# A change to a kernel

A Trainium2 kernel in raw Bass for eight cores. Each change is traced through the code before it is run; then its result is given, and at the end why.

## The inputs

From the reference program:

~~~python
kernel_name = 'mk_prb_d1_jaxref_1024_598236'
def setup_inputs(seed: int = 0):
    np.random.seed(seed)
    _w = jnp.asarray
    def _L0_attn_setup():
        import jax, jax.numpy as jnp
        import numpy as np
        D = 1024
        key = jax.random.key(seed)
        ks = jax.random.split(key, 7)
        s = D ** (-0.5)
        return {'x': jax.random.normal(ks[0], (8, 2048, D), dtype=jnp.float32), 'Wq': jax.random.normal(ks[1], (D, D), dtype=jnp.float32) * s, 'bq': jax.random.normal(ks[2], (D,), dtype=jnp.float32) * 0.01, 'Wk': jax.random.normal(ks[3], (D, D), dtype=jnp.float32) * s, 'bk': jax.random.normal(ks[4], (D,), dtype=jnp.float32) * 0.01, 'Wv': jax.random.normal(ks[5], (D, D), dtype=jnp.float32) * s, 'bv': jax.random.normal(ks[6], (D,), dtype=jnp.float32) * 0.01}
    _L0_attn_in = _L0_attn_setup()
    def _L0_ffn_setup():
        import jax, jax.numpy as jnp
        import numpy as np
        B, S, H, E = (2, 8192, 1024, 8)
        SCALE = 0.5
        key = jax.random.key(seed)
        k1, k2 = jax.random.split(key)
        x = jax.random.normal(k1, (B, S, H), dtype=jnp.float32)
        gate_w = jax.random.normal(k2, (E, H), dtype=jnp.float32) * 0.02
        coeff = SCALE * (1.0 + 0.05 * jnp.arange(E, dtype=jnp.float32))
        expert_w = coeff[:, None, None] * jnp.eye(H, dtype=jnp.float32)
        return {'x': x, 'gate_w': gate_w, 'expert_w': expert_w}
    _L0_ffn_in = _L0_ffn_setup()
    _d = {
        "L0_attn_x": _L0_attn_in["x"],
        "L0_attn_Wq": _L0_attn_in["Wq"],
        "L0_attn_bq": _L0_attn_in["bq"],
        "L0_attn_Wk": _L0_attn_in["Wk"],
        "L0_attn_bk": _L0_attn_in["bk"],
        "L0_attn_Wv": _L0_attn_in["Wv"],
        "L0_attn_bv": _L0_attn_in["bv"],
        "L0_ffn_gate_w": _L0_ffn_in["gate_w"],
        "L0_ffn_expert_w": _L0_ffn_in["expert_w"],
    }
    _x0 = _d["L0_attn_x"]
    _d["L0_attn_x"] = jax.random.normal(jax.random.fold_in(jax.random.key(seed), 1), (8, 4096, 1024), dtype=_x0.dtype)
    del _x0
    return _d
~~~

## The kernel

This version passes the check below. Parts that the changes do not touch are left out, as marked.

~~~python
import contextlib
import numpy as np
import ml_dtypes
import concourse.bass as bass
import concourse.mybir as mybir
from concourse.bass_utils import run_bass_kernel_spmd
F32 = mybir.dt.float32
BF16 = mybir.dt.bfloat16
U32 = mybir.dt.uint32
U8 = mybir.dt.uint8
Act = mybir.ActivationFunctionType
Alu = mybir.AluOpType
AX = mybir.AxisListType.X
S = 4096
D = 1024
E = 8
NT = S // 128
NB = S // 256
NP = 16 * NB
LEAD = 20
NX = 39
C0 = 106
R0 = 90
ROUTE_AT = {R0 + s: k for k, s in enumerate((0, 3, 4, 5, 6, 7, 8, 11))}
PRE = 8
G0 = -LEAD
def half(n):
    return 2 * C0 + 1 + 27 * n // 4
def units_before(c):
    if c <= 0:
        return PRE + max(0, c - G0) * 5 // 8
    return min(4 * NT, units_before(0) + c * 5 // 4)
def early(i):
    return i % 2 == 0 and 12 <= i
T_AT = {half(n): n for n in range(NX)}
H0_AT = {half(n) + 2: n for n in range(NX)}
H1_AT = {half(n) + 4: n for n in range(NX)}
BASE_AT = {c + 1: u // 4 for c in range(G0, NP)
           for u in range(units_before(c), units_before(c + 1)) if u % 4 == 3}
BASE_AT[-LEAD] = 1
LAST = max(NP, half(NX - 1) // 2 + 6)
GROUPS = [(i,) for i in range(4)] + [(i, i + 1) for i in range(4, NT, 2)]
STAT_AFTER = {0: 4, 2: 5, 3: 6, 4: 7}
STAT_AFTER.update({i: i // 2 + 5 for i in range(6, NT - 6, 2)})
def sub_step(b, k):
    return 16 * b + (-3, -2, -1)[k] if k < 3 else 16 * b + 2 * k - 5
SUB_AT = {sub_step(b, k): 8 * b + k for b in range(NB) for k in range(8)}
def build_nc():
    nc = bass.Bass("TRN2", target_bir_lowering=False, dynamic_dma_scratch_size=4096)
    def ext(name, shape, dt=F32):
        return nc.dram_tensor(name, shape, dt, kind="ExternalInput").ap()
    x_h = ext("x", [S, D])
    wq_h = ext("wq", [D, D])
    wk_h = ext("wk", [D, D])
    wv_h = ext("wvT", [D, D])
    ew_h = ext("ewp", [E * 256, 4096])
    gw_h = ext("gwb", [128, E * D])
    bqc_h = ext("bqc", [128, 8])
    bkc_h = ext("bkc", [128, 8])
    bvb_h = ext("bvb", [128, D])
    idm_h = ext("idm", [128, 128])
    idmb_h = ext("idmb", [128, 128], BF16)
    rc_h = ext("rc", [128, 288])
    tri_h = ext("tri", [128, 256], BF16)
    zb_h = ext("zb", [128, D], BF16)
    zf_h = ext("zf", [128, D])
    out_h = nc.dram_tensor("out", [S + 128, D], F32, kind="ExternalOutput").ap()
    s_Q = nc.dram_tensor("s_Q", [NB, 128, 2048], BF16, kind="Internal").ap()
    s_xnb = nc.dram_tensor("s_xnb", [S + 128, D], BF16, kind="Internal").ap()
    s_W = nc.dram_tensor("s_W", [E * 256, 4096], BF16, kind="Internal").ap()
    base = 4224
    RB = base + 131072
    def at(name, shape, dt, off):
        return nc.alloc_sbuf_tensor_at(name, shape, dt, offset=off)
    V = at("V", [128, NT * D], BF16, base)
    xnT = at("xnT", [128, NT * D], BF16, base + 65536)
    ring = at("ring", [128, LEAD * 512], F32, RB)
    Qb = at("Qb", [128, 2 * 2048], BF16, RB + 40960)
    run = at("run", [128, 512], F32, RB + 49152)
    acc = at("acc", [128, 512], F32, RB + 51200)
    stag = at("stag", [128, 2 * D], F32, RB + 53248)
    ZB = RB + 61440
    Wv = at("Wv", [128, 8 * D], BF16, RB)
    Wq = at("Wq", [128, 8 * D], BF16, RB + 16384)
    Wk = at("Wk", [128, 8 * D], BF16, RB + 32768)
    Mt = at("Mt", [128, 8 * D], BF16, RB)
    Qst = at("Qst", [128, 2 * 4096], BF16, RB + 16384)
    xin = at("xin", [128, 6 * D], F32, RB + 49152)
    xnb = at("xnb", [128, 4 * D], BF16, RB + 73728)
    bvb = at("bvb_s", [128, D], F32, ZB + 20480)
    gx = at("gx", [128, D], F32, ZB + 24576)
    g0x = at("g0x", [128, D], F32, RB + 43008)
    px1 = at("px1", [128, 3 * D], F32, RB + 49152)
    G1 = at("G1", [128, 3 * D], F32, ZB)
    G2 = at("G2", [128, 4 * D], F32, ZB + 12288)
    px = at("px", [128, 3 * D], F32, ZB)
    rc = at("rc_s", [128, 288], F32, ZB)
    tri = at("tri_s", [128, 256], BF16, ZB + 1152)
    mxr = at("mxr", [128, 32], F32, ZB + 1664)
    keyr = at("keyr", [128, 256], F32, ZB + 1792)
    kmr = at("kmr", [128, 32], F32, ZB + 2816)
    ohr = at("ohr", [128, 256], BF16, ZB + 2944)
    cpr = at("cpr", [128, 512], F32, ZB + 3456)
    Fr = at("Fr", [128, 256], F32, ZB + 5504)
    exr = at("exr", [128, 256], F32, ZB + 6528)
    r8 = at("r8", [128, 40], F32, ZB + 7552)
    cmr = at("cmr", [128, 256], F32, ZB + 7712)
    ofr = at("ofr", [128, 256], F32, ZB + 8736)
    posr = at("posr", [128, 32], F32, ZB + 9760)
    ttr = at("ttr", [128, 32], F32, ZB + 9888)
    rr = at("rr", [128, 32], F32, ZB + 10016)
    t39 = at("t39", [128, 4 * 39 + 4], F32, ZB + 10144)
    T1r = at("T1r", [128, 32 * 39], BF16, ZB + 10784)
    Bvr = at("Bvr", [128, 32 * 78], BF16, ZB + 13280)
    Ar = at("Ar", [128, 32 * 128], BF16, ZB + 18272)
    We = at("We", [128, 8 * D], BF16, ZB)
    xg = at("xg", [128, D], BF16, ZB + 16384)
    xgT = at("xgT", [128, D], BF16, ZB + 18432)
    ye = at("ye", [128, 2 * D], F32, ZB + 20480)
    fin = at("fin", [128, 2 * D], F32, ZB)
    SB = ZB + 28672
    ident = at("ident", [128, 128], F32, SB)
    identb = at("identb", [128, 128], BF16, SB + 512)
    logit = at("logit", [128, 256], F32, SB + 768)
    mv = at("mv", [128, 64], F32, SB + 1792)
    cq = at("cq", [128, 32], F32, SB + 1792)
    nmean = at("nmean", [128, 32], F32, SB + 2048)
    rstd = at("rstd", [128, 32], F32, SB + 2176)
    nmr = at("nmr", [128, 32], F32, SB + 2304)
    rs1 = at("rs1", [128, 32], F32, SB + 2432)
    perm = at("perm", [128, 39], U32, SB + 2048)
    widx = at("widx", [128, 78], U32, SB + 2208)
    cst = at("cst_s", [128, 8], F32, SB + 2560)
    vb = at("vb", [128, 9], F32, SB + 2592)
    bqc = at("bqc_s", [128, 8], F32, SB + 2656)
    bkc = at("bkc_s", [128, 8], F32, SB + 2688)
    bb = at("bb", [128, 16], BF16, SB + 2720)
    ub = at("ub", [128, 8], BF16, SB + 2752)
    mx = at("mx", [128, 2], F32, SB + 2784)
    linv = at("linv", [128, 2], F32, SB + 2816)
    gsum = at("gsum", [128, 4], F32, SB + 2848)
    lnv = at("lnv", [128, 2], F32, SB + 2880)
    st6 = at("st6", [128, 48], F32, SB + 2912)
    dump = at("dump", [128, D], U8, SB + 2912)
    V3 = V[:].rearrange("p (t f) -> p t f", t=NT)
    xnT4 = xnT[:].rearrange("p (t c s) -> p t c s", t=NT, c=8)
    Qb4 = Qb[:].rearrange("p (a c q) -> p a c q", a=2, c=8)
    ringP = ring[:].bitcast(BF16)
    EPS, ZERO, ONE = cst[:, 0:1], cst[:, 1:2], cst[:, 2:3]
    bqb, bkb = bb[:, 0:8], bb[:, 8:16]
    nc.const_aps.register(F32, 0.0, ZERO)
    nc.const_aps.register(F32, 1e-5, EPS)
    def slot(j):
        o = 512 * (j % LEAD)
        return ring[:, o:o + 512]
    def ptile(c, t, q):
        o = 1024 * (c % LEAD) + 256 * t + 128 * q
        return ringP[:, o:o + 128]
    with contextlib.ExitStack() as es:
        def sem(name):
            return es.enter_context(nc.semaphore(name))
        pO = [es.enter_context(nc.psum_tensor(f"pO{q}", [128, D], F32)) for q in range(2)]
        pS = es.enter_context(nc.psum_tensor("pS", [128, D], F32))
        pM = es.enter_context(nc.psum_tensor("pM", [128, 512], F32))
        pE = es.enter_context(nc.psum_tensor("pE", [128, 512], F32))
        pMb = pM[:].bitcast(BF16)
        pEb = pE[:].bitcast(BF16)
        ld_c = sem("ld_c")
        ld_id = sem("ld_id")
        ld_bv = sem("ld_bv")
        ld_z = sem("ld_z")
        ld_x = [sem(f"ld_x{p}") for p in range(6)]
        ld_wv = [sem(f"ld_wv{p}") for p in range(8)]
        ld_wqk = sem("ld_wqk")
        v_cst = sem("v_cst")
        v_pre = sem("v_pre")
        v_stat = sem("v_stat")
        a_rstd = sem("a_rstd")
        p_nmr = sem("p_nmr")
        a_xnb = sem("a_xnb")
# ... lines 181 to 195 left out
        a_cq = sem("a_cq")
        t_Q = sem("t_Q")
        a_Q = sem("a_Q")
        st_Q = [sem(f"st_Q{p}") for p in range(2)]
        ld_g1 = sem("ld_g1")
        ld_px = [sem(f"ld_px{p}") for p in range(3)]
        v_pd = sem("v_pd")
        ld_g2 = sem("ld_g2")
        ld_g7 = sem("ld_g7")
        v_g2 = sem("v_g2")
        ld_rx = [sem(f"ld_rx{p}") for p in range(3)]
        v_rd = sem("v_rd")
        p_rs1 = sem("p_rs1")
        a_base = sem("a_base")
        st_base = [sem(f"st_base{p}") for p in range(3)]
        ld_Qb = [sem(f"ld_Qb{p}") for p in range(2)]
        t_S = sem("t_S")
        a_S = sem("a_S")
        v_max = sem("v_max")
        v_fold = sem("v_fold")
        t_mT = sem("t_mT")
        v_mx = sem("v_mx")
        t_mB = sem("t_mB")
        v_sub = sem("v_sub")
        a_P = sem("a_P")
        t_PV = sem("t_PV")
        t_last = sem("t_last")
        ld_fin = sem("ld_fin")
        v_fin = sem("v_fin")
        st_fin = sem("st_fin")
        p_add = sem("p_add")
        p_sum = sem("p_sum")
        p_fold = sem("p_fold")
        t_l = sem("t_l")
        v_l = sem("v_l")
        a_O = sem("a_O")
        st_out = sem("st_out")
        cw = sem("cw")
        ld_rc = sem("ld_rc")
        v_oh = sem("v_oh")
        t_cnt = sem("t_cnt")
        v_inv = sem("v_inv")
        t_inv = sem("t_inv")
        v_perm = sem("v_perm")
        ld_w = [sem(f"ld_w{h}") for h in range(2)]
        ld_xg = sem("ld_xg")
        t_xT = sem("t_xT")
        a_xT = sem("a_xT")
        t_H = sem("t_H")
        a_y = sem("a_y")
        st_y = [sem(f"st_y{p}") for p in range(2)]
        blk = es.enter_context(nc.Block("main"))
        @blk.sync
        def _(sy):
            def load_x(i):
                p = i % 6
                sy.dma_start(xin[:, p * D:(p + 1) * D],
                             x_h[i * 128:(i + 1) * 128, :]).then_inc(ld_x[p], 16)
            def g_row(e):
                return gw_h[:, e * D:(e + 1) * D]
            load_x(0)
            sy.dma_start(identb[:], idmb_h).then_inc(ld_id, 16)
            load_x(1)
            load_x(2)
            load_x(3)
            sy.wait_ge(ld_wv[5], 16)
            load_x(4)
            sy.dma_start(bvb[:], bvb_h).then_inc(ld_bv, 16)
            load_x(5)
            sy.dma_start(bqc[:], bqc_h).then_inc(ld_c, 16)
            sy.dma_start(bkc[:], bkc_h).then_inc(ld_c, 16)
            sy.dma_start(ident[:], idm_h).then_inc(ld_c, 16)
            def x_used(i):
                sy.wait_ge(a_xnb, i + 1)
                if early(i):
                    sy.wait_ge(v_x, (i - 12) // 2 + 1)
            def store_xn(i):
                p = i % 4
                sy.dma_start(s_xnb[i * 128:(i + 1) * 128, :],
                             xnb[:, p * D:(p + 1) * D]).then_inc(st_xnb[p], 16)
            for i in range(NT - 6):
                x_used(i)
                load_x(i + 6)
                store_xn(i)
                if i == 5:
                    sy.dma_start(gx[:], g_row(1)).then_inc(ld_gx, 16)
                    sy.dma_start(g0x[:], g_row(0)).then_inc(ld_gx, 16)
            def load_px(i):
                p = (i + 2) % 3
                if i >= 3:
                    sy.wait_ge(v_pd, i - 2)
                sy.dma_start(px1[:, p * D:(p + 1) * D],
                             x_h[i * 128:(i + 1) * 128, :]).then_inc(ld_px[p], 16)
            for i in (26, 27, 28, 29):
                x_used(i)
                store_xn(i)
            load_px(0)
            for k, e in ((2, 0), (0, 2), (1, 3)):
                sy.dma_start(G1[:, k * D:(k + 1) * D], g_row(e)).then_inc(ld_g1, 16)
            x_used(30)
            load_px(1)
            store_xn(30)
            x_used(31)
            store_xn(31)
            for i in range(2, NT):
                load_px(i)
            sy.dma_start(s_xnb[S:S + 128, :], zb_h).then_inc(ld_z, 16)
            sy.dma_start(out_h[S:S + 128, :], zf_h).then_inc(ld_z, 16)
            def load_rx(i):
                p = i % 3
                if i >= 3:
                    sy.wait_ge(st_base[p], 16 * (i // 3))
                sy.dma_start(px[:, p * D:(p + 1) * D],
                             x_h[i * 128:(i + 1) * 128, :]).then_inc(ld_rx[p], 16)
            sy.wait_ge(v_pd, NT)
            sy.dma_start(G2[:, 3 * D:4 * D], g_row(7)).then_inc(ld_g7, 16)
            load_rx(0)
            load_rx(1)
            sy.wait_ge(v_g2, 1)
            load_rx(2)
            for i in range(NT):
                p = i % 3
                sy.wait_ge(a_base, i + 1)
                sy.dma_start(out_h[i * 128:(i + 1) * 128, :],
                             px[:, p * D:(p + 1) * D]).then_inc(st_base[p], 16)
                if i + 3 < NT:
                    load_rx(i + 3)
            for p in range(3):
                sy.wait_ge(st_base[p], 16 * ((NT + 2 - p) // 3))
            sy.dma_start(rc[:], rc_h).then_inc(ld_rc, 16)
            sy.dma_start(tri[:], tri_h).then_inc(ld_rc, 16)
            sy.wait_ge(ld_z, 32)
            sy.wait_ge(t_H, 2 * NX)
            for p in range(2):
                sy.wait_ge(st_y[p], 16 * ((NX + 1 - p) // 2))
            for q in range(2):
                sy.dma_start(fin[:, q * D:(q + 1) * D],
                             out_h[S - 256 + q * 128:S - 128 + q * 128, :]).then_inc(ld_fin, 16)
            for q in range(2):
                sy.wait_ge(v_fin, q + 1)
                sy.dma_start(out_h[S - 256 + q * 128:S - 128 + q * 128, :],
                             fin[:, q * D:(q + 1) * D]).then_inc(st_fin, 16)
            sy.wait_ge(st_fin, 32)
        @blk.gpsimd
        def _(g):
            def load_wqk(n):
                wt, wh = (Wq, wq_h) if n < 8 else (Wk, wk_h)
                k = n % 8
                g.dma_start(wt[:, k * D:(k + 1) * D],
                            wh[k * 128:(k + 1) * 128, :]).then_inc(ld_wqk, 16)
            g.wait_ge(ld_x[0], 16)
            for k in range(8):
                g.dma_start(Wv[:, k * D:(k + 1) * D],
                            wv_h[k * 128:(k + 1) * 128, :]).then_inc(ld_wv[k], 16)
            for k, ts in enumerate(GROUPS):
                if k < 4:
                    continue
                g.wait_ge(a_rstd, k + 1)
                cs = slice(ts[0], ts[-1] + 1)
                g.tensor_tensor(nmr[:, cs], nmean[:, cs], rstd[:, cs],
                                op=Alu.mult).then_inc(p_nmr, 1)
                if k >= 5:
                    load_wqk(k - 5)
                if k >= 15:
                    if k == 15:
                        g.wait_ge(v_gx, 1)
                    load_wqk(k - 2)
            g.tensor_scalar(rs1[:], rstd[:], 1.0, 1.0, op0=Alu.mult,
                            op1=Alu.add).then_inc(p_rs1, 1)
            def cast_w(n):
                r = slice(64 * n, 64 * n + 64)
                g.dma_start(s_W[r, :].rearrange("r (k f) -> (r k) f", f=D),
                            ew_h[r, :].rearrange("r (k f) -> (r k) f", f=D)
                            ).then_inc(cw, 16)
            adds = 0
            def psum(G):
                nonlocal adds
                g.wait_ge(a_P, G + 1)
                o = 1024 * ((2 * G) % LEAD)
                P0, P1 = ringP[:, o:o + 512], ringP[:, o + 1024:o + 1536]
                if G % 8 == 0:
                    if G >= 8:
                        g.wait_ge(t_l, G // 8)
                    g.tensor_tensor(acc[:], P0, P1, op=Alu.add).then_inc(p_sum, 1)
                else:
                    g.wait_ge(p_sum, G)
                    g.tensor_tensor(acc[:], acc[:], P0, op=Alu.add).then_inc(p_add, 1)
                    adds += 1
                    g.wait_ge(p_add, adds)
                    g.tensor_tensor(acc[:], acc[:], P1, op=Alu.add).then_inc(p_sum, 1)
                if G % 8 == 7:
                    g.wait_ge(p_sum, G + 1)
                    g.tensor_tensor(acc[:, 0:256], acc[:, 0:256], acc[:, 256:512],
# ... lines 389 to 391 left out
            def all_scattered():
                if scattered >= 1:
                    g.wait_ge(st_y[0], 16 * ((scattered + 1) // 2))
                if scattered >= 2:
                    g.wait_ge(st_y[1], 16 * (scattered // 2))
            def add_out(b, q):
                i = 2 * b + q
                g.wait_ge(a_O, i + 1)
                g.wait_ge(st_base[i % 3], 16 * (i // 3 + 1))
                g.dma_start(out_h[i * 128:(i + 1) * 128, :], stag[:, q * D:(q + 1) * D],
                            accum_op=Alu.add).then_inc(st_out, 16)
            def gather_w(n, h):
                if n >= 1:
                    g.wait_ge(t_H, 2 * (n - 1) + h + 1)
                g.indirect_dma_start(
                    We[:, h * 4096:(h + 1) * 4096], None,
                    s_W, bass.IndirectOffsetOnAxis(widx[:, 2 * n + h:2 * n + h + 1], 0)
                ).then_inc(ld_w[h], 16)
            def gather_x(n):
                if n >= 1:
                    g.wait_ge(t_xT, n)
                g.indirect_dma_start(
                    xg[:], None, s_xnb, bass.IndirectOffsetOnAxis(perm[:, n:n + 1], 0)
                ).then_inc(ld_xg, 16)
            def scatter_y(n):
                g.wait_ge(a_y, 2 * n + 2)
                g.wait_ge(st_out, 16 * added)
                all_scattered()
                g.indirect_dma_start(
                    out_h, bass.IndirectOffsetOnAxis(perm[:, n:n + 1], 0),
                    ye[:, (n % 2) * D:(n % 2 + 1) * D], None,
                    compute_op=Alu.add).then_inc(st_y[n % 2], 16)
            pending = []
            for c in range(-LEAD, LAST + 1):
                G = (c + 3) // 2
                if c % 2 == 1 and 0 <= G < 8 * NB and G % 8 > 1:
                    psum(G)
                if c % 16 == 15 and 0 <= (c + 1) // 2 < 8 * NB:
                    psum((c + 1) // 2)
                if c % 16 == 0 and 0 <= c < NP:
                    psum(c // 2 + 1)
                n = (c + 18) // 3
                if c % 3 == 0 and 0 <= n < 32:
                    cast_w(n)
                if c == R0 + 12:
                    g.wait_ge(v_perm, 1)
                    for p in range(4):
                        g.wait_ge(st_xnb[p], 16 * 8)
                    g.wait_ge(ld_z, 32)
                    gather_x(0)
                    g.wait_ge(v_perm, 2)
                    g.wait_ge(cw, 16 * 32)
                    gather_w(0, 0)
                    gather_w(0, 1)
                    for p in range(3):
                        g.wait_ge(st_base[p], 16 * ((NT + 2 - p) // 3))
                if c % 16 == 0 and 16 <= c < NP:
                    pending.append(c // 16 - 1)
                due = pending and not C0 <= c <= half(NX - 1) // 2
                for h in (2 * c - 1, 2 * c):
                    if h in T_AT and T_AT[h] + 1 < NX:
                        gather_x(T_AT[h] + 1)
                    if h in H0_AT and H0_AT[h] + 1 < NX:
                        gather_w(H0_AT[h] + 1, 0)
                        due = pending
                    if h in H1_AT and H1_AT[h] + 1 < NX:
                        gather_w(H1_AT[h] + 1, 1)
                if due:
                    b = pending.pop()
                    all_scattered()
                    add_out(b, 0)
                    add_out(b, 1)
                    added += 2
                for h in (2 * c - 2, 2 * c - 1):
                    if h in H1_AT:
                        scatter_y(H1_AT[h])
                        scattered += 1
            g.wait_ge(st_out, 32 * (NB - 1))
            g.wait_ge(st_y[0], 16 * 20)
            g.wait_ge(st_y[1], 16 * 19)
        @blk.vector
        def _(v):
            v.memset(cst[:, 0:1], 1e-5)
            v.memset(cst[:, 1:2], 0.0).then_inc(v_cst, 1)
            v.memset(ONE, 1.0)
            v.memset(logit[:], 0.0)
            def stat(k):
                ts = GROUPS[k]
                for i in ts:
                    p = i % 6
                    v.wait_ge(ld_x[p], 16 * (i // 6 + 1))
                    if i >= 4:
                        v.drain()
                    for h in range(2):
                        o = (i % 4) * 12 + 6 * h
                        v.bn_stats(st6[:, o:o + 6],
                                   xin[:, p * D + h * 512:p * D + (h + 1) * 512])
                v.drain()
                for i in ts:
                    o = (i % 4) * 12
                    v.bn_aggr(mv[:, 2 * i:2 * i + 2], st6[:, o:o + 12])
                v.drain()
                a, b = ts[0], ts[-1] + 1
                mvk = mv[:, 2 * a:2 * b].rearrange("p (i m) -> p i m", m=2)
                v.tensor_scalar(nmean[:, a:b], mvk[:, :, 0], -1.0, None,
                                op0=Alu.mult).then_inc(v_stat, 1)
            def unit(xt, row, i, out):
                v.drain()
                v.scalar_tensor_tensor(dump[:], xt, nmean[:, i:i + 1], row,
                                       op0=Alu.add, op1=Alu.mult, accum_out=out)
            def pass1(i):
                p = (i + 2) % 3
                v.wait_ge(ld_px[p], 16 * (i // 3 + 1))
                xt = px1[:, p * D:(p + 1) * D]
                if not early(i):
                    unit(xt, gx[:], i, logit[:, 8 * i + 1:8 * i + 2])
                unit(xt, G1[:, 0:D], i, logit[:, 8 * i + 2:8 * i + 3])
                unit(xt, G1[:, D:2 * D], i, logit[:, 8 * i + 3:8 * i + 4])
                v.drain()
                v.sem_inc(v_pd, 1)
            for k in range(4):
                stat(k)
            for i in range(4):
                v.wait_ge(t_tp, i + 1)
                v.tensor_copy(xnT[:, i * D:(i + 1) * D], (pMb, pEb)[i % 2][:]
                              ).then_inc(v_xnT, 1)
            v.wait_ge(ld_bv, 16)
            pV = [pO[0], pO[1], pS]
            for i in range(NT):
                v.wait_ge(t_V, i + 1)
                v.tensor_tensor(V[:, i * D:(i + 1) * D], pV[i % 3][:], bvb[:],
                                op=Alu.add).then_inc(v_V, 1)
                if i in STAT_AFTER:
                    stat(STAT_AFTER[i])
                if i == 7:
                    v.wait_ge(ld_gx, 32)
                    v.tensor_tensor(gx[:], gx[:], g0x[:], op=Alu.subtract).then_inc(v_gx, 1)
                if i == 8:
                    v.wait_ge(ld_c, 48)
                    v.tensor_copy(bqb, bqc[:])
                    v.tensor_copy(bkb, bkc[:]).then_inc(v_pre, 1)
                if i % 2 == 1 and i + 5 < NT and early(i + 5):
                    p = (i + 5) % 6
                    unit(xin[:, p * D:(p + 1) * D], gx[:], i + 5,
                         logit[:, 8 * i + 41:8 * i + 42])
                    v.drain()
                    v.sem_inc(v_x, 1)
            v.wait_ge(ld_g1, 48)
            for k in range(2):
                v.tensor_tensor(G1[:, k * D:(k + 1) * D], G1[:, k * D:(k + 1) * D],
                                G1[:, 2 * D:3 * D], op=Alu.subtract)
            for i in range(NT):
                pass1(i)
            v.wait_ge(a_cq, 1)
            v.wait_ge(ld_g2, 48)
            for k in range(4):
                if k == 3:
                    v.wait_ge(ld_g7, 16)
                op = v.tensor_tensor(G2[:, k * D:(k + 1) * D], G2[:, k * D:(k + 1) * D],
                                     G1[:, 2 * D:3 * D], op=Alu.subtract)
            op.then_inc(v_g2, 1)
            def unit2(u):
                i, r = divmod(u, 4)
                p = i % 3
                if r == 0:
                    v.wait_ge(ld_rx[p], 16 * (i // 3 + 1))
                unit(px[:, p * D:(p + 1) * D], G2[:, r * D:(r + 1) * D], i,
                     logit[:, 8 * i + 4 + r:8 * i + 5 + r])
                if r == 3:
                    v.drain()
                    v.sem_inc(v_rd, 1)
            for u in range(PRE):
                unit2(u)
            def runmax(j):
                k = j % 16
                b = j // 16
                v.wait_ge(a_S, j + 1)
                ps = pS[:, (j % 2) * 512:(j % 2 + 1) * 512]
                if k == 0:
                    if b >= 1:
                        v.wait_ge(t_mT, b)
                    v.tensor_copy(run[:], ps).then_inc(v_max, 1)
                else:
                    v.drain()
                    v.tensor_tensor(run[:], run[:], ps, op=Alu.max).then_inc(v_max, 1)
                if k == 15:
                    v.drain()
                    v.tensor_tensor(run[:, 0:256], run[:, 0:256], run[:, 256:512],
                                    op=Alu.max).then_inc(v_fold, 1)
            def rowmax(b):
                v.wait_ge(t_mT, b + 1)
                v.tensor_reduce(mx[:], pM[:, 0:256].rearrange("p (q k) -> p q k", q=2),
                                axis=AX, op=Alu.max)
                v.drain()
                v.tensor_tensor(mx[:], mx[:], cq[:, 2 * b:2 * b + 2], op=Alu.add)
                v.drain()
                v.tensor_tensor(mx[:], mx[:], cq[:, 2 * b:2 * b + 2],
                                op=Alu.subtract).then_inc(v_mx, 1)
            def sub(G):
                if G % 8 == 0:
                    v.wait_ge(t_mB, G // 8 + 1)
                o = 512 * ((2 * G) % LEAD)
                s4 = ring[:, o:o + 1024].rearrange("p (t q) -> p t q", t=4)
                v.tensor_tensor(s4, s4, pM[:, 256:512].unsqueeze(1).to_broadcast([128, 4, 256]),
                                op=Alu.subtract).then_inc(v_sub, 1)
# ... lines 597 to 611 left out
            def mid(ap, n):
                return ap.unsqueeze(1).to_broadcast([128, n, ap.shape[1]])
            def last(ap, n):
                return ap.unsqueeze(2).to_broadcast([128, ap.shape[1], n])
            def route(k):
# ... lines 617 to 674 left out
                if k == 7:
# ... lines 676 to 699 left out
                    v.sem_inc(v_perm, 1)
            for c in range(-LEAD, LAST + 1):
                if c % 16 == 14 and 0 <= c < NP:
                    v.wait_ge(t_l, c // 16 + 1)
                    v.reciprocal(linv[:], pM[:, 0:2]).then_inc(v_l, 1)
                first = c in SUB_AT and SUB_AT[c] % 8 == 0
                if c in SUB_AT and not first:
                    sub(SUB_AT[c])
                if c + LEAD < NP:
                    runmax(c + LEAD)
                if (c + 4) % 16 == 0 and 0 <= (c + 4) // 16 < NB:
                    rowmax((c + 4) // 16)
# ... lines 712 to 725 left out
        def _(a):
            a.wait_ge(v_cst, 1)
            a.activation(lnv[:, 0:1], EPS, Act.Ln, bias=EPS, scale=1.0)
            def small(k):
                b, e = GROUPS[k][0], GROUPS[k][-1] + 1
                a.wait_ge(v_stat, k + 1)
                mvk = mv[:, 2 * b:2 * e].rearrange("p (i m) -> p i m", m=2)
                a.drain()
                a.activation(lnv[:, 0:e - b], mvk[:, :, 1], Act.Ln, bias=EPS, scale=1.0)
                a.drain()
                a.activation(rstd[:, b:e], lnv[:, 0:e - b], Act.Exp, bias=ZERO,
                             scale=-0.5).then_inc(a_rstd, 1)
            def norm(i):
# ... lines 739 to 748 left out
                a.activation(xnb[:, (i % 4) * D:(i % 4 + 1) * D],
                             xin[:, (i % 6) * D:(i % 6 + 1) * D], Act.Identity,
                             bias=nmr[:, i:i + 1], scale=rstd[:, i:i + 1]
                             ).then_inc(a_xnb, 1)
            tpb = [pMb, pEb]
            def keep(i):
                a.wait_ge(t_tp, i + 1)
                a.copy(xnT[:, i * D:(i + 1) * D], tpb[i % 2][:]).then_inc(a_xnT, 1)
# ... lines 757 to 766 left out
            norm(7)
            for i in range(6, NT):
                keep(i)
                if i % 2 == 0 and i + 2 < NT:
                    small(i // 2 + 3)
                if i + 2 < NT:
                    norm(i + 2)
            a.wait_ge(t_u, 1)
# ... lines 775 to 782 left out
            def base(i):
                a.wait_ge(v_rd, i + 1)
                xp = px[:, (i % 3) * D:(i % 3 + 1) * D]
                a.activation(xp, xp, Act.Identity, bias=nmr[:, i:i + 1],
                             scale=rs1[:, i:i + 1]).then_inc(a_base, 1)
# ... lines 788 to 792 left out
            for k in range(64):
# ... lines 794 to 804 left out
                if k == 15:
                    a.wait_ge(v_V, NT)
                    for p in range(4):
                        a.wait_ge(st_xnb[p], 16 * 8)
# ... lines 809 to 819 left out
            def evict_x(n):
                a.wait_ge(t_xT, n + 1)
                if n >= 1:
                    a.wait_ge(t_H, 2 * n)
                a.copy(xgT[:], pEb[:]).then_inc(a_xT, 1)
            def evict_y(n, h):
                a.wait_ge(t_H, 2 * n + h + 1)
                if n >= 2 and h == 0:
                    a.wait_ge(st_y[n % 2], 16 * (n // 2))
                o = (n % 2) * D + h * 512
                a.copy(ye[:, o:o + 512], pE[:]).then_inc(a_y, 1)
            def evict_job(h):
                if h in T_AT:
                    evict_x(T_AT[h])
                if h in H0_AT:
                    evict_y(H0_AT[h], 0)
                if h in H1_AT:
                    evict_y(H1_AT[h], 1)
            for c in range(-LEAD, LAST + 1):
                if c % 16 == 15 and 0 <= c < NP - 1:
                    b = c // 16
                    a.wait_ge(v_l, b + 1)
# ... lines 842 to 847 left out
                evict_job(2 * c)
                j = c + LEAD
                if j < NP:
                    a.wait_ge(t_S, j + 1)
                    if c >= 0:
# ... lines 853 to 861 left out
                if c - 1 in SUB_AT:
                    G = SUB_AT[c - 1]
                    a.wait_ge(v_sub, G + 1)
                    o = 512 * ((2 * G) % LEAD)
                    src = ring[:, o:o + 1024].rearrange("p (a s) -> p a s", a=2)
                    dst = ringP[:, 2 * o:2 * o + 2048].rearrange(
# ... lines 868 to 874 left out
        def _(t):
            t.wait_ge(ld_id, 16)
            tpb = [pMb, pEb]
            def turn(i):
                t.wait_ge(a_xnb, i + 1)
                if i >= 6:
                    t.wait_ge(a_xnT, i - 5)
                elif i >= 2:
                    t.wait_ge(v_xnT, i - 1)
                for dc in range(8):
                    tr = t.transpose(tpb[i % 2][:, dc * 128:(dc + 1) * 128],
                                     xnb[:, (i % 4) * D + dc * 128:
                                         (i % 4) * D + (dc + 1) * 128], identb[:])
                tr.then_inc(t_tp, 1)
            pX = [pO[0], pO[1], pS]
            def vmm(i, dc):
                for h in range(2):
                    mm = t.matmul(pX[i % 3][:, h * 512:(h + 1) * 512], xnT4[:, i, dc, :],
                                  Wv[:, dc * D + h * 512:dc * D + (h + 1) * 512],
                                  start=(dc == 0), stop=(dc == 7))
                return mm
# ... lines 896 to 898 left out
            for dc in range(8):
# ... lines 900 to 902 left out
                for i in range(3):
                    mm = vmm(i, dc)
                    if dc == 7:
                        mm.then_inc(t_V, 1)
            for i in range(3, NT):
                if 3 < i < NT - 1:
                    turn(i + 1)
                t.wait_ge(v_xnT, 4) if i == 3 else t.wait_ge(a_xnT, i - 3)
# ... lines 911 to 924 left out
            for c in range(8):
                if c < 3:
                    t.wait_ge(v_V, (NT - 1, NT, NT - 2)[c])
                else:
                    t.wait_ge(a_M, c - 2)
# ... lines 930 to 936 left out
            t.wait_ge(a_u, 1)
            for j in range(8):
                for ec in range(8):
                    mm = t.matmul(pM[:, j:j + 1], Wk[:, ec * D + j * 128:ec * D + (j + 1) * 128],
                                  bqb[:, ec:ec + 1], start=(ec == 0), stop=(ec == 7))
            for ec in range(8):
                t.matmul(pM[:, 8:9], bkb[:, ec:ec + 1].to_broadcast([128, 128]),
                         bqb[:, ec:ec + 1], start=(ec == 0), stop=(ec == 7))
            for i in range(NT):
                for dc in range(8):
                    mm = t.matmul(pM[:, 16 + i:17 + i], xnT4[:, i, dc, :], ub[:, dc:dc + 1],
                                  start=(dc == 0), stop=(dc == 7))
            mm.then_inc(t_vb, 1)
            bank = [pO[0][:, 0:512], pO[0][:, 512:D], pO[1][:, 0:512], pO[1][:, 512:D],
                    pS[:, 0:512], pS[:, 512:D]]
            t.wait_ge(a_M, 8)
            for k in range(64):
                gq, j = divmod(k, 8)
                if k >= 6:
                    t.wait_ge(a_Q, k - 5)
                for dc in range(8):
                    mm = t.matmul(bank[k % 6], Mt[:, dc * D + j * 128:dc * D + (j + 1) * 128],
                                  xnT4[:, 4 * gq:4 * gq + 4, dc, :],
                                  start=(dc == 0), stop=(dc == 7))
                mm.then_inc(t_Q, 1)
            def scores(j):
                b, k = divmod(j, 16)
                if j == 0:
                    t.wait_ge(a_Q, 60)
                if j >= 2:
                    t.wait_ge(v_max, j - 1)
                if k == 0 and b >= 2:
                    t.wait_ge(ld_Qb[b % 2], 16 * (b // 2))
                for kt in range(2):
                    o = (j % 2) * 512 + kt * 256
                    for dc in range(8):
                        mm = t.matmul(pS[:, o:o + 256], xnT4[:, 2 * k + kt, dc, :],
                                      Qb4[:, b % 2, dc, :], start=(dc == 0), stop=(dc == 7))
                mm.then_inc(t_S, 1)
            def pv(c):
                b, k = divmod(c, 16)
                if k % 2 == 0:
                    t.wait_ge(a_P, c // 2 + 1)
                if k == 0:
                    t.wait_ge(a_O, 2 * b - 1) if b else t.wait_ge(a_Q, 64)
                if c == NP - 1:
                    for q in range(2):
                        for kt in range(2):
                            for h in range(2):
                                mm = t.matmul(pO[q][:, h * 512:(h + 1) * 512],
                                              ptile(c, kt, q),
                                              V3[:, 2 * k + kt, h * 512:(h + 1) * 512],
                                              start=False, stop=(kt == 1))
                        mm.then_inc(t_last, 1)
                    return
                for kt in range(2):
                    for q in range(2):
                        if k + kt == 0 and q == 1 and b:
                            t.wait_ge(a_O, 2 * b)
                        for h in range(2):
                            mm = t.matmul(pO[q][:, h * 512:(h + 1) * 512], ptile(c, kt, q),
                                          V3[:, 2 * k + kt, h * 512:(h + 1) * 512],
                                          start=(k + kt == 0), stop=(k == 15 and kt == 1))
                mm.then_inc(t_PV, 1)
            def turn_xg(n):
                t.wait_ge(ld_xg, 16 * (n + 1))
                t.wait_ge(a_y, 2 * n) if n else t.wait_ge(v_perm, 1)
                for dc in range(8):
                    tr = t.transpose(pEb[:, dc * 128:(dc + 1) * 128],
                                     xg[:, dc * 128:(dc + 1) * 128], identb[:])
                tr.then_inc(t_xT, 1)
            def expert(n, h):
                t.wait_ge(ld_w[h], 16 * (n + 1))
                t.wait_ge(a_xT, n + 1) if h == 0 else t.wait_ge(a_y, 2 * n + 1)
                for dc in range(8):
                    mm = t.matmul(pE[:], xgT[:, dc * 128:(dc + 1) * 128],
                                  We[:, h * 4096 + dc * 512:h * 4096 + (dc + 1) * 512],
                                  start=(dc == 0), stop=(dc == 7))
                mm.then_inc(t_H, 1)
            def job(h):
                if h in T_AT:
                    turn_xg(T_AT[h])
                if h in H0_AT:
                    expert(H0_AT[h], 0)
                if h in H1_AT:
                    expert(H1_AT[h], 1)
            for c in range(-LEAD, LAST + 1):
                if 0 <= c < NP:
                    pv(c)
                job(2 * c)
                if c + LEAD < NP:
                    scores(c + LEAD)
                b = (c + 4) // 16
                if (c + 4) % 16 == 0 and 0 <= b < NB:
                    t.wait_ge(v_fold, b + 1)
                    if b == 0:
                        t.wait_ge(a_cq, 1)
                    else:
                        t.wait_ge(v_sub, 8 * b)
                    if b >= 2:
                        t.wait_ge(v_l, b - 1)
                    for q in range(2):
                        tr = t.transpose(pM[:, q * 128:(q + 1) * 128],
                                         run[:, q * 128:(q + 1) * 128], ident[:])
                    tr.then_inc(t_mT, 1)
                b = (c + 3) // 16
                if (c + 3) % 16 == 0 and 0 <= b < NB:
                    t.wait_ge(v_mx, b + 1)
                if (c + 3) % 16 == 0 and b >= 1:
                    t.wait_ge(p_fold, b)
                    for q in range(2):
                        lm = t.matmul(pM[:, q:q + 1], acc[:, q * 128:(q + 1) * 128],
                                      ONE, start=True, stop=True)
                    lm.then_inc(t_l, 1)
                if (c + 3) % 16 == 0 and 0 <= b < NB:
                    for q in range(2):
                        tr = t.transpose(pM[:, 256 + q * 128:256 + (q + 1) * 128],
                                         mx[:, q:q + 1].to_broadcast([128, 128]), ident[:])
                    tr.then_inc(t_mB, 1)
                if c == R0 + 2:
                    t.wait_ge(v_oh, 1)
                    t.matmul(pE[:, 0:256], tri[:, 128:256], ohr[:], start=True, stop=True)
                    t.matmul(pE[:, 256:512], tri[:, 0:128], ohr[:],
                             start=True, stop=True).then_inc(t_cnt, 1)
                if c == R0 + 10:
                    t.wait_ge(v_inv, 2)
                    for i in range(NT):
                        mm = t.matmul(pE[:, 0:78], Ar[:, i * 128:(i + 1) * 128],
                                      Bvr[:, i * 78:(i + 1) * 78],
                                      start=(i == 0), stop=(i == NT - 1))
                    mm.then_inc(t_inv, 1)
                job(2 * c + 1)
    return nc
def _host_inputs(inputs):
    f32 = np.float32
    bf = ml_dtypes.bfloat16
    def arr(n):
        return np.asarray(inputs[n], f32)
    ew = arr("L0_ffn_expert_w")
    p = np.arange(128, dtype=f32)
    rc = np.zeros((128, 288), f32)
    rc[:, 0:8] = 8 - np.arange(8)
    rc[:, 8:40] = 128 * np.arange(32)
    rc[:, 40:79] = 128 * np.arange(1, 40)
    rc[:, 79:118] = np.arange(39)
    rc[:, 118:150] = np.arange(1, 33)
    rc[:, 150:278] = np.arange(128)
    rc[:, 278] = p
    rc[:, 279] = S + 128 + p
    rc[:, 280] = 2 * p
    tri = np.zeros((128, 256), f32)
    tri[:, 0:128] = p[:, None] < p[None, :]
    tri[:, 128:256] = 1.0
    ewp = ew.reshape(E, 2, 512, 8, 128).transpose(0, 4, 1, 3, 2).reshape(E * 256, 4096)
    return {
        "wq": np.ascontiguousarray(arr("L0_attn_Wq")),
        "wk": np.ascontiguousarray(arr("L0_attn_Wk")),
        "wvT": np.ascontiguousarray(arr("L0_attn_Wv").T),
        "ewp": np.ascontiguousarray(ewp),
        "gwb": np.ascontiguousarray(np.broadcast_to(
            arr("L0_ffn_gate_w").reshape(1, E * D), (128, E * D))),
        "bqc": np.ascontiguousarray(arr("L0_attn_bq").reshape(8, 128).T),
        "bkc": np.ascontiguousarray(arr("L0_attn_bk").reshape(8, 128).T),
        "bvb": np.ascontiguousarray(np.broadcast_to(arr("L0_attn_bv"), (128, D))),
        "idm": np.eye(128, dtype=f32),
        "idmb": np.eye(128, dtype=bf),
        "rc": rc,
        "tri": tri.astype(bf),
        "zb": np.zeros((128, D), bf),
        "zf": np.zeros((128, D), f32),
    }
_NC_CACHE = {}
def kernel(L0_attn_x, L0_attn_Wq, L0_attn_bq, L0_attn_Wk, L0_attn_bk,
           L0_attn_Wv, L0_attn_bv, L0_ffn_gate_w, L0_ffn_expert_w):
    inputs = dict(L0_attn_Wq=L0_attn_Wq, L0_attn_bq=L0_attn_bq,
                  L0_attn_Wk=L0_attn_Wk, L0_attn_bk=L0_attn_bk, L0_attn_Wv=L0_attn_Wv,
                  L0_attn_bv=L0_attn_bv, L0_ffn_gate_w=L0_ffn_gate_w,
                  L0_ffn_expert_w=L0_ffn_expert_w)
    shared = _host_inputs(inputs)
# ... lines 1116 to 1127 left out
~~~

## The check

Each version is built for the chip and then run in the instruction-level simulator with its race detector on. The run must end, and the outputs must be finite and agree with the reference within bounds. A version can fail by a data race, a semaphore race, a deadlock, NaN or inf, wrong values, a read of memory that it has not written, or a refusal by the build. The simulator fills memory that was never written with NaN and refuses most reads of bytes that still belong to an earlier tile. The race detector takes semaphore waits and drains, with what follows from them, as order. Queue order serves between TensorE's matmuls and transposes, except in the row-tile case below; on another engine it does not order a compute instruction's write after an earlier compute instruction's read, whatever the distance. It also counts as data races, when nothing orders them, two engines on one PSUM bank and 32-partition quadrant, reads included; two matmuls from different row tiles of one tiling mode into one bank and quadrant; and two Pool instructions in which different Q7 cores both read or both write the same 16 partitions, the cores being counted from each operand's start partition. A wait on an engine's compute instruction covers its earlier compute instructions. Most reads of SBUF or PSUM bytes last written under another tensor's name are refused, padding included.

## Change 1, to the kernel above

~~~diff
--- before.py
+++ after.py
@@ -32,6 +32,7 @@
     return min(4 * NT, units_before(0) + c * 5 // 4)
 def early(i):
     return i % 2 == 0 and 12 <= i
+PASS1 = [26, 30, 31] + list(range(26)) + [27, 28, 29]
 T_AT = {half(n): n for n in range(NX)}
 H0_AT = {half(n) + 2: n for n in range(NX)}
 H1_AT = {half(n) + 4: n for n in range(NX)}
@@ -280,25 +281,23 @@
                 if i == 5:
                     sy.dma_start(gx[:], g_row(1)).then_inc(ld_gx, 16)
                     sy.dma_start(g0x[:], g_row(0)).then_inc(ld_gx, 16)
-            def load_px(i):
-                p = (i + 2) % 3
-                if i >= 3:
-                    sy.wait_ge(v_pd, i - 2)
+            def load_px(k):
+                p = (k + 2) % 3
+                i = PASS1[k]
+                sy.wait_ge(v_pd, k - 2)
                 sy.dma_start(px1[:, p * D:(p + 1) * D],
                              x_h[i * 128:(i + 1) * 128, :]).then_inc(ld_px[p], 16)
             for i in (26, 27, 28, 29):
                 x_used(i)
                 store_xn(i)
-            load_px(0)
             for k, e in ((2, 0), (0, 2), (1, 3)):
                 sy.dma_start(G1[:, k * D:(k + 1) * D], g_row(e)).then_inc(ld_g1, 16)
             x_used(30)
-            load_px(1)
             store_xn(30)
             x_used(31)
             store_xn(31)
-            for i in range(2, NT):
-                load_px(i)
+            for k in range(3, NT):
+                load_px(k)
             sy.dma_start(s_xnb[S:S + 128, :], zb_h).then_inc(ld_z, 16)
             sy.dma_start(out_h[S:S + 128, :], zf_h).then_inc(ld_z, 16)
             def load_rx(i):
@@ -499,9 +498,11 @@
                 v.drain()
                 v.scalar_tensor_tensor(dump[:], xt, nmean[:, i:i + 1], row,
                                        op0=Alu.add, op1=Alu.mult, accum_out=out)
-            def pass1(i):
-                p = (i + 2) % 3
-                v.wait_ge(ld_px[p], 16 * (i // 3 + 1))
+            def pass1(k):
+                p = (k + 2) % 3
+                i = PASS1[k]
+                if k >= 3:
+                    v.wait_ge(ld_px[p], 16 * (k // 3))
                 xt = px1[:, p * D:(p + 1) * D]
                 if not early(i):
                     unit(xt, gx[:], i, logit[:, 8 * i + 1:8 * i + 2])
@@ -1021,11 +1022,11 @@
                 if h in H1_AT:
                     expert(H1_AT[h], 1)
             for c in range(-LEAD, LAST + 1):
+                if c + LEAD < NP:
+                    scores(c + LEAD)
+                job(2 * c)
                 if 0 <= c < NP:
                     pv(c)
-                job(2 * c)
-                if c + LEAD < NP:
-                    scores(c + LEAD)
                 b = (c + 4) // 16
                 if (c + 4) % 16 == 0 and 0 <= b < NB:
                     t.wait_ge(v_fold, b + 1)
~~~

### Trace

1. The diff, hunk by hunk.
 - Hunk 1 adds `PASS1`, a list that puts tiles 26, 30 and 31 first, then 0 to 25, then 27 to 29.
 - Hunk 2 (sync queue) makes `load_px` take a position `k`, removes `load_px(0)`, `load_px(1)` and `load_px(2)`, and starts the loop at 3. It touches `px1`, `ld_px` and `v_pd`.
 - Hunk 3 (Vector) makes `pass1(k)` use tile `PASS1[k]` and wait on `ld_px` only for `k >= 3`. It touches `px1`, `nmean` and `logit`.
 - Hunk 4 (TensorE) moves `scores(c + LEAD)` ahead of `job(2 * c)` and `pv(c)`. It touches pS, pE, pO, `t_S`, `t_PV` and `t_H`.

2. `PASS1` has 3 + 26 + 3 = 32 entries and names each tile of 0 to 31 once. Each `logit` column group is therefore still computed once, with index `8 * i` taken from the tile and not from the position. Coverage is complete.

3. Counts on `ld_px`. Loads now run for k = 3 to 31. Slot `(k + 2) % 3` is 2 for k = 3, 0 for k = 4 and 1 for k = 5. The wait `16 * (k // 3)` asks for 16 at k = 3, which the first load into slot 2 gives. At k = 16 the slot is 0 and the loads into it so far are k = 4, 7, 10, 13, 16, five of them; `16 // 3` is 5. At k = 31 the slot is 0 and the loads are 4, 7, ..., 31, ten of them; `31 // 3` is 10. The values agree.

4. Reuse of slots. `load_px(3)` waits `v_pd` for 1, which is pass 0, the reader of slot 2. `load_px(4)` waits for 2, and pass 1 read slot 0. `load_px(31)` waits for 29, which covers pass 28, the last reader of slot 0 (30 % 3 = 0). `v.drain()` precedes `v.sem_inc(v_pd, 1)`, so the read is finished before the increment. ScalarE also reads these bytes as `xin` in `norm`; `x_used(26)`, `x_used(30)` and `x_used(31)` are still issued on the sync queue before `load_px(3)`, and `a_xnb` is the norm's own increment. No overwrite comes early.

5. What do passes 0, 1 and 2 read? No DMA fills `px1` for them now. `px1` is at RB + 49152 with 3 * 4096 bytes, and `xin` is at RB + 49152 with 6 * 4096 bytes. So slot p of `px1` is exactly slot p of `xin`.
 Pass 0 uses tile 26 and slot 2; 26 % 6 is 2. Pass 1 uses tile 30 and slot 0; 30 % 6 is 0. Pass 2 uses tile 31 and slot 1; 31 % 6 is 1. The last loads into these slots are `load_x(26)`, `load_x(30)` and `load_x(31)`, issued at i = 20, 24 and 25 of the first sync loop. The numbers lying there are the intended ones.

6. Is that read ordered after the load? Vector itself waited on `ld_x[p]` in `stat` for tiles 26, 30 and 31 before it normalised them, so the landed data is ordered before pass 0. Nothing prints a write of slots 0 to 2 in between: `G1` starts at ZB = RB + 61440, which is where `px1` ends, and `g0x` ends at RB + 47104. No data race arises here.

7. Under which name were those bytes last written? The writer is `sy.dma_start(xin[:, p * D:(p + 1) * D], ...)`. The reader is `xt = px1[:, p * D:(p + 1) * D]`, passed to `unit(xt, G1[:, 0:D], i, ...)`. `xin` and `px1` are two separate allocations, `at("xin", ...)` and `at("px1", ...)`, and not a bitcast view of one tensor as `ringP` is of `ring`.
 Before `load_px(3)`, no instruction writes under the name `px1`. `load_px(3)` itself waits for `v_pd` 1, which comes only after pass 0. So at pass 0 every byte of `px1` slot 2 still belongs to `xin`. The check refuses this read of bytes last written under another tensor's name, even though the values are right. Pass 0 meets this on its first `scalar_tensor_tensor`; tile 26 is `early`, so the first is the one with `G1[:, 0:D]`. Passes 1 and 2 would meet the same.

8. Does any other name in the old path escape the rule in the same manner? The `early` units read `xin[:, p * D:(p + 1) * D]` under the name that the DMA wrote. The old `load_px(0)` wrote `px1` before pass 0 read it. So the aliasing read is new in this change, and not a habit of the kernel.

9. G1's load position. The three `g_row` DMAs still follow `x_used(26)` to `x_used(29)`. `G1` overlays `xin` slots 3 to 5, which last held tiles 27, 28 and 29. Their norms are covered by `a_xnb` and the early unit of 28 by `v_x`. Vector waits `ld_g1` for 48 before it uses `G1`. That remains ordered.

10. TensorE order: can it deadlock? `scores(j)` with j = c + 20 waits `v_max` for j - 1, so `runmax(j - 2)` and hence `a_S` for j - 2, whose ring slot was freed by `pv(c - 2)`, issued two trips before. At c = 0, j = 20 needs `v_max` 19, from trips before c = 0. `job(2 * c)` waits on `a_xT`, `a_y`, `ld_w` and `ld_xg`; ScalarE's `evict_job(2 * c)` stands ahead of its `t_S` wait for the trip, and earlier evictions come from trips before. None of these needs `pv(c)` on the printed lines.

11. Does ScalarE's write of ring slot `j % 20` still wait for `pv(c)`, which reads the same slot? Formerly `t_S` at j + 1 covered `pv(c)`, since it was issued before. Now it does not, and the lines under `if c >= 0:` (853 to 861) are left out. Whether `t_PV` is waited there cannot be seen. The verdict does not rest on it, because trips with c >= 0 come well after pass 0 in any case.

12. Weighing. Step 7 is certain on every schedule: pass 0 has no write under `px1` before it. It falls before the main loop, ahead of the open question of step 11. Counts, slots and values of hunks 2 and 3 hold. The forecast is a refusal of the first `px1` read, because those bytes still belong to `xin`.

Verdict before the run: it reads memory that it has not written, or goes out of bounds (chance of passing: 4 in 100).

### Result

The version read memory that it had not written, or went out of bounds.

~~~text
RuntimeError: Attempt to read data for sbuf tensor px1_60 (id: 23) accessed memory that's potentially conflicting with
  - xin_55 (line 75, 
~~~

## Trying a fix

Step 7 found it: px1_60 is what `pass1(0)` reads, and xin_55 is the tensor whose DMAs last wrote those bytes. The text is cut after xin_55's line number. Passes 0 to 2 need the name `xin`; ScalarE's slot reuse, step 11, needs its own `t_PV` wait.

~~~diff
--- before.py
+++ after.py
@@ -504,5 +504,6 @@
                 if k >= 3:
                     v.wait_ge(ld_px[p], 16 * (k // 3))
-                xt = px1[:, p * D:(p + 1) * D]
+                src = xin if k < 3 else px1
+                xt = src[:, p * D:(p + 1) * D]
                 if not early(i):
                     unit(xt, gx[:], i, logit[:, 8 * i + 1:8 * i + 2])
@@ -852,4 +853,5 @@
                     a.wait_ge(t_S, j + 1)
                     if c >= 0:
+                        a.wait_ge(t_PV, c + 1)
                         a.wait_ge(p_sum, c // 2 + 1)
                     if j == 8:
~~~

Slots 2, 0 and 1 of `xin` hold tiles 26, 30 and 31, so the first three passes read the right bytes under the written name; later passes keep `px1`. The wait for `t_PV` at c + 1 orders slot reuse after `pv(c)`, whose own inputs come from earlier ScalarE trips, so no cycle is seen. The left-out lines may still rely on the old TensorE order, which is the main remaining risk. Chance of passing: 85 in 100.

The patched version passed the check.

The run confirms that reading positions 0 to 2 through `xin` satisfies the check; the patched version was not run on a chip. That hunk only quiets the check: the same bytes are read at the same time. "ScalarE's slot reuse, step 11, needs its own `t_PV` wait" rests partly on left-out lines, and no run tested the wait alone. The patch's context lines show that the body of `if c >= 0:` held only the `p_sum` wait, which does not order `pv(c)`. If none of the lines still left out holds such a wait on every trip with c >= 0, the added one restores the order that the old TensorE order gave through `t_S`; otherwise it is redundant.

## Why change 1 failed

The rule that decides the case is the check's own: most reads of bytes last written under another tensor's name, this one included, are refused, whatever the addresses, values and waits. `at("xin", ...)` and `at("px1", ...)` are two names over one offset.

In the kernel before the change, `load_px(0)` to `load_px(2)` rewrote the slots under `px1` first.

On a chip (not run) this read should be harmless: the slots hold tiles 26, 30 and 31, and Vector itself waited for `ld_x` in `stat`. Only the checker objects to this read.

The trace in hindsight. The forecast before the change was run was right, and step 7 decided it. The `ld_px` counts recompute (1, 5 and 10 loads for k = 3, 16 and 31), as do slots 2, 0 and 1 for tiles 26, 30 and 31.

Step 6 is false in "before it normalised them", said of Vector: Vector takes the statistics, and ScalarE's `norm` normalises. The `ld_x` waits it relies on do stand in `stat`.

Steps 10 and 11 touch ScalarE lines left out. The first result leaves step 11's doubt open, as that run ended earlier. The patched version keeps `scores` ahead of `pv` and passes with a `t_PV` wait for c + 1, so the new TensorE order builds no deadlock there. The patch's context shows no such wait in the body of `if c >= 0:`; whether the lines still left out held one stays unseen.

To carry over. When a change drops a reload and reads bytes left by an earlier load at the same offset, check that the read goes through the tensor name that wrote them. Right addresses, values and waits do not satisfy this check.
